# A change to a kernel

A Trainium2 kernel in raw Bass. Each change is traced through the code before it is run; then its result is given, and at the end why.

## The inputs

From the reference program:

~~~python
kernel_name = 'mk_macaron_d1_jaxref_r8_38d75e'
_drawn_inputs = setup_inputs
def setup_inputs(seed: int=0):
    np.random.seed(seed)
    _w = jnp.asarray
    def _L0_attn_setup():
        import jax, jax.numpy as jnp
        import numpy as np
        D_MODEL = 128
        Q_HEADS = 16
        KV_HEADS = 4
        HEAD_DIM = D_MODEL // Q_HEADS
        KV_DIM = HEAD_DIM * KV_HEADS
        GROUPS = Q_HEADS // KV_HEADS
        LN_EPS = 1e-05
        NEG_INF = -10000000000.0
        key = jax.random.key(seed)
        ks = jax.random.split(key, 6)
        b, n = (2, 256)
        def xavier(k, fan_in, fan_out):
            limit = np.sqrt(6.0 / (fan_in + fan_out)).astype(np.float32)
            return jax.random.uniform(k, (fan_in, fan_out), jnp.float32, -limit, limit)
        return {'x': jax.random.normal(ks[0], (b, n, D_MODEL), jnp.float32), 'Wq': xavier(ks[1], D_MODEL, D_MODEL), 'bq': jnp.zeros((D_MODEL,), jnp.float32), 'Wk': xavier(ks[2], D_MODEL, KV_DIM), 'bk': jnp.zeros((KV_DIM,), jnp.float32), 'Wv': xavier(ks[3], D_MODEL, KV_DIM), 'bv': jnp.zeros((KV_DIM,), jnp.float32), 'ln_g': jnp.ones((D_MODEL,), jnp.float32), 'ln_b': jnp.zeros((D_MODEL,), jnp.float32), 'Wo': xavier(ks[4], D_MODEL, D_MODEL), 'bo': jnp.zeros((D_MODEL,), jnp.float32)}
    _L0_attn_in = _L0_attn_setup()
    def _L0_ffn_setup():
        import jax, jax.numpy as jnp
        import numpy as np
        DIM = 128
        HIDDEN = 384
        SCALE = 1.0 / 127.0
        def _dequant(w_int, dtype):
            return w_int.astype(dtype) * jnp.asarray(SCALE, dtype)
        key = jax.random.key(seed)
        k_x, k_g, k_u, k_d = jax.random.split(key, 4)
        x = jax.random.normal(k_x, (4, 256, DIM), dtype=jnp.float32)
        w_gate = jax.random.randint(k_g, (HIDDEN, DIM), -127, 128, dtype=jnp.int32)
        w_up = jax.random.randint(k_u, (HIDDEN, DIM), -127, 128, dtype=jnp.int32)
        w_down = jax.random.randint(k_d, (DIM, HIDDEN), -127, 128, dtype=jnp.int32)
        return {'x': x, 'w_gate': w_gate, 'w_up': w_up, 'w_down': w_down}
    _L0_ffn_in = _L0_ffn_setup()
    _d = {'L0_attn_x': _L0_attn_in['x'], 'L0_attn_Wq': _L0_attn_in['Wq'], 'L0_attn_bq': _L0_attn_in['bq'], 'L0_attn_Wk': _L0_attn_in['Wk'], 'L0_attn_bk': _L0_attn_in['bk'], 'L0_attn_Wv': _L0_attn_in['Wv'], 'L0_attn_bv': _L0_attn_in['bv'], 'L0_attn_ln_g': _L0_attn_in['ln_g'], 'L0_attn_ln_b': _L0_attn_in['ln_b'], 'L0_attn_Wo': _L0_attn_in['Wo'], 'L0_attn_bo': _L0_attn_in['bo'], 'L0_ffn_w_gate': _L0_ffn_in['w_gate'], 'L0_ffn_w_up': _L0_ffn_in['w_up'], 'L0_ffn_w_down': _L0_ffn_in['w_down']}
    _x0 = _d['L0_attn_x']
    _d['L0_attn_x'] = jax.random.normal(jax.random.fold_in(jax.random.key(seed), 1), (8, 512, 128), dtype=_x0.dtype)
    del _x0
    return _d
def setup_inputs(seed=0):
    import zlib
    import numpy as np
    out = dict(_drawn_inputs(seed))
    spreads = {'L0_attn_bq': (0.0, 0.8),
     'L0_attn_bk': (0.0, 0.8),
     'L0_attn_bv': (0.0, 0.8),
     'L0_attn_ln_g': (1.0, 0.6),
     'L0_attn_ln_b': (0.0, 0.8),
     'L0_attn_bo': (0.0, 0.8)}
    factors = {'L0_attn_Wq': 8.0, 'L0_attn_Wk': 8.0, 'L0_attn_Wv': 8.0, 'L0_attn_Wo': 7.215}
    for name, (base, spread) in spreads.items():
        noise = np.random.default_rng([zlib.crc32(name.encode()), seed]).standard_normal(out[name].shape)
        drawn = base * np.exp(spread * noise) if base else spread * noise
        out[name] = jnp.asarray(drawn.astype(out[name].dtype))
    for name, factor in factors.items():
        out[name] = (out[name] * factor).astype(out[name].dtype)
    return out
~~~

## The kernel

This version passes the check below.

~~~python
from contextlib import ExitStack
import numpy as np
import concourse.bass as bass
from concourse import mybir
F32 = mybir.dt.float32
F16 = mybir.dt.float16
BF16 = mybir.dt.bfloat16
I32 = mybir.dt.int32
ALU = mybir.AluOpType
ACT = mybir.ActivationFunctionType
AX = mybir.AxisListType
P = 128
ENTRIES, TOKENS, D = 8, 512, 128
TILES = TOKENS // P
G, H, HD = 4, 4, 8
KB = 32
BLOCKS = TOKENS // KB
CHUNKS = 3
HIDDEN = CHUNKS * P
EPS = 1e-5
WSCALE = 2.0 ** -7
QSCALE = float(HD) ** -0.5
TANH_SCALE = 0.5 * 128.0 / 127.0
FFN_SCALE = 0.25 * (128.0 / 127.0) ** 3
MASKED = -1e30
PROBS_RING = 8
ADDED = 9
PACK = {}
_at = 0
for _name, _n in (("wqkv", G * P + 2 * P), ("wo", D), ("ln_b", P), ("bo", D),
                  ("bq", G), ("bk", 1), ("bv", 1), ("ln_g", 1), ("ident", P), ("mask_s", P), ("mask_t", P),
                  ("eye", KB), ("block", H * HD), ("low_q", 1), ("low_k", 1), ("neg_half", TILES), ("eps", TILES), ("minus_one", TILES), ("zero", 1)):
    PACK[_name] = (_at, _at + _n)
    _at += _n
PACKED = _at
SCORE_TILES = [(t, tuple(range(h, h + n))) for t in range(BLOCKS)
               for n in ((4 if t < 4 else 2 if t < 8 else 1),) for h in range(0, H, n)]
FIRST_HALF = sum(t < BLOCKS // 2 for t, _ in SCORE_TILES)
def spread(stage, pieces, start, end, cost=None):
    cost = cost or [1] * len(pieces)
    total, at, placed = sum(cost), 0, []
    for piece, c in zip(pieces, cost):
        placed.append((start + (end - start) * at / total, (stage,) + piece))
        at += c
    return placed
def timeline():
    placed = spread("S", [("keys", 0)] + [("queries", g) for g in range(G)] + [("values", 0)], *AT_PROJECTIONS)
    scores = spread("S", [("scores", s) for s in range(len(SCORE_TILES))], *AT_SCORES,
                    [KB * (t + 1) * len(heads) + 130 for t, heads in SCORE_TILES])
    placed += scores
    placed += [(scores[FIRST_HALF][0] - 1e-6, ("S", "maxima", 0)), (AT_SCORES[1], ("S", "maxima", 1))]
    probs = spread("P", [("probs", u) for u in range(BLOCKS)], *AT_PROBS,
                   [TOKENS - KB * u + 60 for u in range(BLOCKS)])
    placed += probs
    places = [at for at, _ in probs] + [AT_PROBS[1]] * 2
    placed += [(places[u + 1] + 1e-6, ("P", "mix", u)) for u in range(BLOCKS)]
    placed += [(at, ("B",) + piece) for at, piece in AT_BACK]
    placed += [(at, ("F",) + piece) for at, piece in AT_FRONT]
    return [item for _, item in sorted(placed, key=lambda x: x[0])]
AT_PROJECTIONS = (0.0, 0.07)
AT_SCORES = (0.11, 0.97)
AT_PROBS = (0.03, 0.95)
AT_BACK = [(0.04, ("sums", 0)), (0.10, ("turn_out", 0)), (0.14, ("stats", "inner")), (0.21, ("norm", "inner")),
           (0.24, ("turn", "inner")), (0.30, ("out_proj", 0)), (0.34, ("stats", "ln3")), (0.41, ("norm", "ln3")),
           (0.45, ("turn", "ln3")), (0.52, ("hidden", 0)), (0.55, ("gated", 0)), (0.59, ("parts", 0)),
           (0.60, ("hidden", 1)), (0.63, ("gated", 1)), (0.67, ("parts", 1)),
           (0.68, ("hidden", 2)), (0.71, ("gated", 2)), (0.75, ("parts", 2)), (0.85, ("down", 0))]
AT_FRONT = [(0.01, ("stats", "ln1")), (0.08, ("norm", "ln1")), (0.12, ("turn", "ln1")),
            (0.17, ("hidden", 0)), (0.20, ("gated", 0)), (0.25, ("parts", 0)),
            (0.26, ("hidden", 1)), (0.29, ("gated", 1)), (0.35, ("parts", 1)),
            (0.36, ("hidden", 2)), (0.39, ("gated", 2)), (0.44, ("parts", 2)), (0.55, ("down", 0)), (0.60, ("carry", 0)),
            (0.61, ("stats", "ln2")), (0.70, ("norm", "ln2")), (0.80, ("turn", "ln2"))]
def work_uses(item):
    stage, what, k = item
    n = {"keys": 1, "queries": 1, "values": 1, "scores": 1, "sums": 1, "turn_out": 2, "turn": 1,
         "hidden": 2, "down": 1, "out_proj": 1}.get(what, 0)
    return [(stage, what, k, j) for j in range(n)]
SCORE_BANKS, OTHER_BANKS = 2, 2
WORK = SCORE_BANKS + OTHER_BANKS
ST_BANKS = 3
STAGES = "FSPB"
NORM_ON_SCALAR = ("ln1", "ln2", "inner", "ln3")
TIMELINE = timeline()
USES = [u for item in TIMELINE for u in work_uses(item)]
SLOT = {u: i % SCORE_BANKS for i, u in enumerate(u for u in USES if u[1] == "scores")}
SLOT.update({u: SCORE_BANKS + i % OTHER_BANKS for i, u in enumerate(u for u in USES if u[1] != "scores")})
PER = {s: {stage: sum(1 for u in USES if SLOT[u] == s and u[0] == stage) for stage in STAGES}
       for s in range(WORK)}
UNITS = [(u, g, n) for u in range(BLOCKS) for n in (1 if TOKENS - KB * u > 256 else 2 if TOKENS - KB * u >= 128 else 4,)
         for g in range(0, G, n)]
assert len(UNITS) % ST_BANKS == 0
UNITS_UPTO = [sum(1 for v, _, _ in UNITS if v <= u) for u in range(BLOCKS)]
class Step:
    LEAD = {"F": 2, "S": 1, "P": 0, "B": -1}
    def __init__(self, b, parity):
        self.b, self.parity = b, parity
        self.before = {stage: b + lead for stage, lead in self.LEAD.items()}
        self.stages = STAGES
        if isinstance(b, int):
            self.stages = [stage for stage in STAGES if 0 <= self.before[stage] < ENTRIES]
            self.before = {stage: min(max(n, 0), ENTRIES) for stage, n in self.before.items()}
    def items(self):
        return [i for i in TIMELINE if i[0] in self.stages]
    def upto(self, stage, per, k):
        return self.before[stage] * per + k
    def work(self, use):
        s = SLOT[use]
        rank = sum(1 for u in USES[:USES.index(use) + 1] if SLOT[u] == s and u[0] in self.stages)
        return self.work_before(s) + rank
    def work_before(self, slot):
        if isinstance(self.b, int):
            return sum(n * PER[slot][stage] for stage, n in self.before.items())
        return self.b * sum(PER[slot].values()) + sum(PER[slot][stage] * lead for stage, lead in self.LEAD.items())
def wait_for(eng, sem, value):
    if not isinstance(value, int) or value > 0:
        eng.wait_ge(sem, value)
def macaron(nc, x, packed, wgu, wd, out):
    x_v = x.rearrange("e (i p) d -> e p i d", p=P)
    out_v = out.rearrange("e (i p) d -> e p i d", p=P)
    with ExitStack() as ctx:
        def sb(name, shape, dt=F32):
            return ctx.enter_context(nc.sbuf_tensor(name, [P] + shape, dt))
        def sem(name):
            return ctx.enter_context(nc.semaphore(name))
        params = sb("params", [PACKED])
        def par(name):
            a, z = PACK[name]
            return params[:, a:z]
        wgu_i = sb("wgu_i", [2 * HIDDEN], I32)
        wd_i = sb("wd_i", [HIDDEN], I32)
        wgu_s = sb("wgu_s", [2 * HIDDEN], F16)
        wd_s = sb("wd_s", [HIDDEN], F16)
        NQKV = G * P + 2 * P
        w_hi = sb("w_hi", [NQKV], F16)
        w_lo = sb("w_lo", [NQKV], F16)
        wo_g = sb("wo_g", [D])
        wo_hi = sb("wo_hi", [D], F16)
        wo_lo = sb("wo_lo", [D], F16)
        bo_all = sb("bo_all", [D])
        bq_s = sb("bq_s", [G])
        mask_s = sb("mask_s_b", [P], BF16)
        mask_t = sb("mask_t_b", [P], BF16)
        eye = sb("eye_b", [KB], BF16)
        ident = par("ident")
        WK, WV = G * P, G * P + P
        x_in = sb("x_in", [TILES, D])
        x_front = sb("x_front", [TILES, D])
        x_mid = sb("x_mid", [ENTRIES, TILES, D])
        x_att = sb("x_att", [TILES, D])
        y = sb("y", [TILES, D])
        ln = {}
        for name in ("ln1", "ln2", "inner", "ln3"):
            ln[name] = dict(
                bn=sb(f"{name}_bn", [TILES, 6]), mv=sb(f"{name}_mv", [TILES, 2]), rstd=sb(f"{name}_rstd", [TILES]),
                var=sb(f"{name}_var", [TILES]), s_var=sem(f"{name}_var_eps"),
                minus=sb(f"{name}_minus_rstd", [TILES]), s_minus=sem(f"{name}_minus_rstd_ready"),
                shift=sb(f"{name}_shift", [TILES]), s_shift=sem(f"{name}_shift_ready"),
                xn=sb(f"{name}_xn", [TILES, D]), hi=sb(f"{name}_hi", [TOKENS], F16), lo=sb(f"{name}_lo", [TOKENS], F16),
                s_bn=sem(f"{name}_tile_stats"), s_mv=sem(f"{name}_moments"), s_rstd=sem(f"{name}_rstd_ready"),
                s_xn=sem(f"{name}_normalised"), s_hi=sem(f"{name}_high_part"))
        gate = sb("gate", [1])
        attended = sb("attended", [TILES, D])
        ln["ln1"]["src"], ln["ln2"]["src"], ln["inner"]["src"], ln["ln3"]["src"] = x_in, x_front, attended, x_att
        ffn = {}
        for st in "FB":
            ffn[st] = dict(
                th=sb(f"{st}_th", [2, TOKENS]), a=sb(f"{st}_a", [2, TOKENS]), h=sb(f"{st}_h", [CHUNKS, TOKENS]),
                hi=sb(f"{st}_hhi", [CHUNKS, TOKENS], F16), lo=sb(f"{st}_hlo", [CHUNKS, TOKENS], F16),
                s_th=sem(f"{st}_tanh_ready"), s_hi=sem(f"{st}_hidden_high"), s_lo=sem(f"{st}_hidden_low"))
        q_hi = sb("q_hi", [2, TOKENS], F16)
        q_f = sb("q_f", [2, TOKENS])
        q_rows = sb("q_rows", [2, BLOCKS, G, KB], F16)
        k_rows = sb("k_rows", [TOKENS], F16)
        k_diag = sb("k_diag", [2, BLOCKS, H, KB], F16)
        v_turned = sb("v_turned", [TOKENS])
        v_diag = sb("v_diag", [2, BLOCKS, H * HD])
        m_all = sb("m_all", [2, H, 8])
        m_parts = sb("m_parts", [2, 2, KB], F16)
        m_turned = sb("m_turned", [2, 2, KB], F16)
        probs = sb("probs", [PROBS_RING, G, TOKENS])
        prob_sum = sb("prob_sum", [G, TOKENS])
        num_t = sb("num_t", [TOKENS])
        den_t = sb("den_t", [TOKENS])
        rden = sb("rden", [TILES * G * H])
        work = ctx.enter_context(nc.psum_tensor("work", [P, WORK, 512], F32))
        mix = ctx.enter_context(nc.psum_tensor("mix", [P, 512], F32))
        st_ps = ctx.enter_context(nc.psum_tensor("st_ps", [P, ST_BANKS, 512], F32))
        def bank(use):
            return work[:, SLOT[use], :]
        params_loaded, ints_loaded, x_loaded, y_free = sem("params_loaded"), sem("ints_loaded"), sem("x_loaded"), sem("y_free")
        weights_ready, wo_scaled, w_high, bias_product = sem("weights_ready"), sem("wo_scaled"), sem("w_high"), sem("bias_product")
        k_cleared = sem("k_diag_cleared")
        filled = [sem(f"work{s}_filled") for s in range(WORK)]
        drained = [sem(f"work{s}_drained") for s in range(WORK)]
        q_high, q_done, k_done, k_placed = sem("q_high"), sem("q_rows_ready"), sem("k_rows_ready"), sem("k_diag_ready")
        v_done = sem("v_diag_ready")
        m_high, m_split, m_turn, m_in_rows = sem("m_high"), sem("m_split"), sem("m_turned_ready"), sem("m_in_q_rows")
        st_filled, exp_done, mix_done, sum_done = sem("st_filled"), sem("exp_done"), sem("mix_done"), sem("prob_sum_done")
        num_out = sem("num_out")
        x_mid_done = sem("x_mid_done")
        SETUP = 9
        block = ctx.enter_context(nc.Block())
        def run(eng, piece):
            for b in range(-2, 1):
                step(eng, piece, Step(b, b % 2))
            with eng.Fori(1, 4, 2) as b:
                step(eng, piece, Step(b, 1))
                step(eng, piece, Step(b + 1, 0))
            for b in range(5, ENTRIES + 1):
                step(eng, piece, Step(b, b % 2))
        def st_tile(st, e, n, w):
            return st_ps[:, e % ST_BANKS, 0:n * w].rearrange("p (j w) -> p j w", w=w)
        def step(eng, piece, st):
            for item in st.items():
                piece(st, *item)
        def wait_drained(eng, st, use):
            eng.wait_ge(drained[SLOT[use]], st.work(use))
        def wait_filled(eng, st, use):
            eng.wait_ge(filled[SLOT[use]], st.work(use))
        @block.sync
        def _(sp):
            sp.dma_start(x_in[:, :, :], x_v[0]).then_inc(x_loaded, 16)
            sp.dma_start(params[:, :], packed).then_inc(params_loaded, 16)
            sp.dma_start(wgu_i[:, :], wgu).then_inc(ints_loaded, 16)
            sp.dma_start(wd_i[:, :], wd).then_inc(ints_loaded, 16)
            def piece(st, stage, what, k):
                if (stage, what) == ("F", "down") and (not isinstance(st.b, int) or st.b + 3 < ENTRIES):
                    wait_drained(sp, st, (stage, what, k, 0))
                    sp.dma_start(x_in[:, :, :], x_v[bass.ds(st.b + 3, 1)].rearrange("a p i d -> p (a i) d")
                                 ).then_inc(x_loaded, 16)
                if what == "maxima":
                    sp.wait_ge(m_turn, st.upto("S", 2, k + 1))
                    for g in range(G):
                        for part in range(2):
                            row = 3 * HD + part
                            sp.dma_start(
                                q_rows[row:row + 3 * KB + 1:KB, 1 - st.parity, 8 * k:8 * k + 8, g, :],
                                m_turned[KB * g:KB * g + KB, k, part, :]).then_inc(m_in_rows, 16)
                if (stage, what) == ("B", "down"):
                    wait_drained(sp, st, (stage, what, k, 0))
                    sp.dma_start(out_v[bass.ds(st.b - 1, 1)].rearrange("a p i d -> p (a i) d"), y[:, :, :]
                                 ).then_inc(y_free, 16)
            run(sp, piece)
            sp.wait_ge(y_free, 16 + 16 * ENTRIES)
        @block.tensor
        def _(pe):
            mm = nc.tensor.matmul
            pe.wait_ge(params_loaded, 16)
            mm(mix[:, 0:D], par("ln_b"), par("wo"), start=True, stop=True).then_inc(bias_product, 1)
            pe.wait_ge(weights_ready, SETUP)
            pe.wait_ge(k_cleared, 1)
            def begin(st, use):
                wait_for(pe, drained[SLOT[use]], st.work(use) - 1)
                return bank(use)
            def turn_tiles(st, use, src):
                ps = begin(st, use)
                for i in range(TILES):
                    last = nc.tensor.transpose(ps[:, P * i:P * i + P], src[:, P * i:P * i + P], ident)
                last.then_inc(filled[SLOT[use]], 1)
            def three_passes(ps, w_a, w_b, x_a, x_b, start):
                mm(ps, w_a, x_a, start=start, stop=False, skip_group_check=True)
                mm(ps, w_a, x_b, start=False, stop=False, skip_group_check=True)
                return mm(ps, w_b, x_a, start=False, stop=True, skip_group_check=True)
            def piece(st, stage, what, k):
                uses = work_uses((stage, what, k))
                if what in ("keys", "queries", "values"):
                    x2 = ln["ln2"]
                    a = {"keys": WK, "queries": P * k, "values": WV}[what]
                    if what == "keys":
                        s = SLOT[("F", "turn", "ln2", 0)]
                        pe.wait_ge(drained[s], st.work_before(s))
                    ps = begin(st, uses[0])
                    three_passes(ps, w_hi[:, a:a + P], w_lo[:, a:a + P], x2["hi"][:, :], x2["lo"][:, :], True
                                 ).then_inc(filled[SLOT[uses[0]]], 1)
                elif what == "scores":
                    t, heads = SCORE_TILES[k]
                    n = KB * (t + 1)
                    if k == 0:
                        pe.wait_ge(q_done, st.upto("S", G, G))
                        pe.wait_ge(k_placed, st.upto("S", 1, 1))
                    ps = begin(st, uses[0])
                    for j, h in enumerate(heads):
                        mm(ps[:, n * j:n * j + n], q_rows[:, 1 - st.parity, t, :, :], k_diag[:, 1 - st.parity, 0:t + 1, h, :],
                           start=(j == 0), stop=False, skip_group_check=True)
                    diag = ps[:, 0:n * len(heads)].rearrange("p (j n) -> p j n", n=n)[:, :, n - KB:n]
                    mm(diag, mask_s[:, :], eye[:, :].unsqueeze(1).to_broadcast([P, len(heads), KB]),
                       start=False, stop=True, skip_group_check=True).then_inc(filled[SLOT[uses[0]]], 1)
                elif what == "probs":
                    if k == 0:
                        pe.wait_ge(m_in_rows, st.upto("P", 2 * 2 * G * 16, 2 * 2 * G * 16))
                    w = TOKENS - KB * k
                    for e, (u, g, n) in enumerate(UNITS):
                        if u != k:
                            continue
                        wait_for(pe, exp_done, st.upto("P", len(UNITS), e + 1 - ST_BANKS))
                        o = st_tile(st, e, n, w)
                        for j in range(n):
                            mm(o[:, j, :], k_diag[:, st.parity, u, :, :], q_rows[:, st.parity, u:BLOCKS, g + j, :],
                               start=(j == 0), stop=False, skip_group_check=True)
                        mm(o[:, :, 0:KB], mask_t[:, :], eye[:, :].unsqueeze(1).to_broadcast([P, n, KB]),
                           start=False, stop=True, skip_group_check=True).then_inc(st_filled, 1)
                elif what == "mix":
                    w = TOKENS - KB * k
                    pe.wait_ge(exp_done, st.upto("P", len(UNITS), UNITS_UPTO[k]))
                    if k == 0:
                        pe.wait_ge(v_done, st.upto("P", 1, 1))
                        wait_for(pe, num_out, st.upto("P", 1, 0))
                    for g in range(G):
                        last = mm(mix[KB * g:KB * g + KB, KB * k:TOKENS], v_diag[:, st.parity, k, :], probs[:, k % PROBS_RING, g, 0:w],
                                  start=(k == 0), stop=(k == BLOCKS - 1), skip_group_check=True)
                    last.then_inc(mix_done, 1)
                elif what == "sums":
                    pe.wait_ge(sum_done, st.upto("B", ADDED, ADDED))
                    ps = begin(st, uses[0])
                    for g in range(G):
                        mm(ps[KB * g:KB * g + KB, :], par("block"), prob_sum[:, g, :], start=True, stop=False,
                           skip_group_check=True)
                    for u in range(ADDED, BLOCKS):
                        for g in range(G):
                            last = mm(ps[KB * g:KB * g + KB, KB * u:TOKENS], par("block"),
                                      probs[:, u % PROBS_RING, g, 0:TOKENS - KB * u], start=False, stop=(u == BLOCKS - 1),
                                      skip_group_check=True)
                    last.then_inc(filled[SLOT[uses[0]]], 1)
                elif what == "turn_out":
                    pe.wait_ge(num_out, st.upto("B", 1, 1))
                    turn_tiles(st, uses[0], num_t)
                    wait_drained(pe, st, ("B", "sums", 0, 0))
                    turn_tiles(st, uses[1], den_t)
                elif what == "turn":
                    L = ln[k]
                    pe.wait_ge(L["s_xn"], st.upto(stage, 1, 1))
                    turn_tiles(st, uses[0], L["xn"][:, :, :].rearrange("p i d -> p (i d)"))
                elif what == "hidden":
                    L, F = ln["ln1" if stage == "F" else "ln3"], ffn[stage]
                    if k == 0:
                        wait_low(st, "ln1" if stage == "F" else "ln3")
                    for j in range(2):
                        ps = begin(st, uses[j])
                        w = wgu_s[:, HIDDEN * j + P * k:HIDDEN * j + P * k + P]
                        mm(ps, w, L["hi"][:, :], start=True, stop=False)
                        mm(ps, w, L["lo"][:, :], start=False, stop=True).then_inc(filled[SLOT[uses[j]]], 1)
                elif what == "down":
                    F = ffn[stage]
                    pe.wait_ge(F["s_lo"], st.upto(stage, CHUNKS, CHUNKS))
                    ps = begin(st, uses[0])
                    for i in range(TILES):
                        for c in range(CHUNKS):
                            for part in ("hi", "lo"):
                                first, stop = (i == 0 and c == 0 and part == "hi"), (c == CHUNKS - 1 and part == "lo")
                                last = mm(ps[:, P * i:P * i + P], F[part][:, c, P * i:P * i + P], wd_s[:, P * c:P * c + P],
                                          start=first, stop=stop, skip_group_check=True)
                    last.then_inc(filled[SLOT[uses[0]]], 1)
                elif what == "out_proj":
                    L = ln["inner"]
                    wait_low(st, "inner")
                    ps = begin(st, uses[0])
                    for i in range(TILES):
                        o, t = ps[:, P * i:P * i + P], slice(P * i, P * i + P)
                        mm(o, L["hi"][:, t], wo_hi[:, :], start=(i == 0), stop=False, skip_group_check=True)
                        mm(o, L["hi"][:, t], wo_lo[:, :], start=False, stop=False, skip_group_check=True)
                        last = mm(o, L["lo"][:, t], wo_hi[:, :], start=False, stop=True, skip_group_check=True)
                    last.then_inc(filled[SLOT[uses[0]]], 1)
            def wait_low(st, name):
                wait_drained(pe, st, ("F" if name == "ln1" else "B", "turn", name, 0))
            run(pe, piece)
        @block.scalar
        def _(act):
            activate = nc.scalar.activation
            act.wait_ge(weights_ready, SETUP)
            def piece(st, stage, what, k):
                uses = work_uses((stage, what, k))
                if what in ("keys", "queries"):
                    if what == "keys":
                        i, scale, bias = 0, 1.0, par("bk")
                        wait_for(act, q_done, st.upto("S", G, 0))
                    else:
                        i, scale, bias = (k + 1) % 2, QSCALE, bq_s[:, k:k + 1]
                        if k == 1:
                            act.wait_ge(k_done, st.upto("S", 1, 1))
                        elif k > 1:
                            act.wait_ge(q_done, st.upto("S", G, k - 1))
                    wait_filled(act, st, uses[0])
                    activate(q_hi[:, i, :], bank(uses[0]), ACT.Identity, bias=bias, scale=scale).then_inc(q_high, 1)
                    activate(q_f[:, i, :], bank(uses[0]), ACT.Identity, bias=bias, scale=scale
                             ).then_inc(drained[SLOT[uses[0]]], 1)
                elif what == "values":
                    wait_filled(act, st, uses[0])
                    activate(v_turned[:, :], bank(uses[0]), ACT.Identity, bias=par("bv")).then_inc(drained[SLOT[uses[0]]], 1)
                elif what == "probs":
                    w = TOKENS - KB * k
                    wait_for(act, mix_done, st.upto("P", BLOCKS, k + 1 - PROBS_RING))
                    if k >= PROBS_RING:
                        act.wait_ge(sum_done, st.upto("P", ADDED, min(max(k + 1 - PROBS_RING, 2), ADDED)))
                    elif k == 0:
                        wait_for(act, sum_done, st.upto("P", ADDED, 0))
                    for e, (u, g, n) in enumerate(UNITS):
                        if u != k:
                            continue
                        act.wait_ge(st_filled, st.upto("P", len(UNITS), e + 1))
                        activate(probs[:, k % PROBS_RING, g:g + n, 0:w], st_tile(st, e, n, w), ACT.Exp
                                 ).then_inc(exp_done, 1)
                elif what == "norm" and k in NORM_ON_SCALAR:
                    L = ln[k]
                    act.wait_ge(L["s_shift"], st.upto(stage, 1, 1))
                    for i in range(TILES):
                        last = activate(L["xn"][:, i, :], L["src"][:, i, :], ACT.Identity, bias=L["shift"][:, i:i + 1],
                                        scale=L["rstd"][:, i:i + 1])
                    last.then_inc(L["s_xn"], 1)
                elif what == "sums":
                    act.wait_ge(mix_done, st.upto("B", BLOCKS, BLOCKS))
                    nc.scalar.copy(num_t[:, :], mix[:, :]).then_inc(num_out, 1)
                    wait_filled(act, st, uses[0])
                    nc.scalar.copy(den_t[:, :], bank(uses[0])).then_inc(drained[SLOT[uses[0]]], 1)
                elif what == "turn":
                    wait_filled(act, st, uses[0])
                    nc.scalar.copy(ln[k]["hi"][:, :], bank(uses[0])).then_inc(ln[k]["s_hi"], 1)
                elif what == "hidden":
                    F = ffn[stage]
                    wait_filled(act, st, uses[0])
                    activate(F["th"][:, k % 2, :], bank(uses[0]), ACT.Tanh, scale=TANH_SCALE).then_inc(F["s_th"], 1)
                elif what == "parts":
                    F = ffn[stage]
                    wait_drained(act, st, (stage, "hidden", k, 1))
                    nc.scalar.copy(F["hi"][:, k, :], F["h"][:, k, :]).then_inc(F["s_hi"], 1)
            run(act, piece)
        @block.vector
        def _(dve):
            v = nc.vector
            dve.wait_ge(params_loaded, 16)
            v.tensor_copy(w_hi[:, :], par("wqkv")).then_inc(w_high, 1)
            v.tensor_scalar(wo_g[:, :], par("wo"), par("ln_g"), None, ALU.mult).then_inc(wo_scaled, 1)
            v.tensor_copy(mask_s[:, :], par("mask_s")).then_inc(weights_ready, 1)
            v.tensor_copy(mask_t[:, :], par("mask_t")).then_inc(weights_ready, 1)
            v.tensor_copy(eye[:, :], par("eye")).then_inc(weights_ready, 1)
            v.tensor_scalar(bq_s[:, :], par("bq"), QSCALE, None, ALU.mult).then_inc(weights_ready, 1)
            dve.wait_ge(w_high, 1)
            v.tensor_tensor(w_lo[:, :], par("wqkv"), w_hi[:, :], ALU.subtract).then_inc(weights_ready, 1)
            dve.wait_ge(wo_scaled, 1)
            v.tensor_copy(wo_hi[:, :], wo_g[:, :]).then_inc(w_high, 1)
            dve.wait_ge(w_high, 2)
            v.tensor_tensor(wo_lo[:, :], wo_g[:, :], wo_hi[:, :], ALU.subtract).then_inc(weights_ready, 1)
            dve.wait_ge(bias_product, 1)
            v.tensor_tensor(bo_all[:, :], mix[:, 0:D], par("bo"), ALU.add).then_inc(weights_ready, 1)
            dve.wait_ge(ints_loaded, 32)
            v.tensor_scalar(wgu_s[:, :], wgu_i[:, :], WSCALE, None, ALU.mult).then_inc(weights_ready, 1)
            v.tensor_scalar(wd_s[:, :], wd_i[:, :], WSCALE, None, ALU.mult).then_inc(weights_ready, 1)
            dve.wait_ge(weights_ready, SETUP)
            dve.wait_ge(k_cleared, 1)
            def piece(st, stage, what, k):
                uses = work_uses((stage, what, k))
                if what in ("keys", "queries"):
                    wait_drained(dve, st, uses[0])
                    i = 0 if what == "keys" else (k + 1) % 2
                    o, low, s = ((k_rows[:, :].rearrange("p (u c) -> p u c", c=KB), par("low_k"), k_done)
                                 if what == "keys" else (q_rows[:, 1 - st.parity, :, k, :], par("low_q"), q_done))
                    v.scalar_tensor_tensor(out=o, in0=q_hi[:, i, :].rearrange("p (u c) -> p u c", c=KB), scalar=low,
                                           in1=q_f[:, i, :].rearrange("p (u c) -> p u c", c=KB),
                                           op0=ALU.mult, op1=ALU.add).then_inc(s, 1)
                if what == "keys":
                    dve.wait_ge(k_done, st.upto("S", 1, 1))
                    for h in range(H):
                        r = slice(KB * h, KB * h + KB)
                        last = v.tensor_copy(k_diag[r, 1 - st.parity, :, h, :], k_rows[r, :].rearrange("p (u c) -> p u c", c=KB))
                    last.then_inc(k_placed, 1)
                elif what == "values":
                    wait_drained(dve, st, uses[0])
                    v.transpose(v_diag[:, 1 - st.parity, :, :].rearrange("p u c -> p (u c)"), v_turned[:, :]).then_inc(v_done, 1)
                elif what == "scores":
                    t, heads = SCORE_TILES[k]
                    n, nh = KB * (t + 1), len(heads)
                    wait_filled(dve, st, uses[0])
                    v.tensor_reduce(m_all[:, t // 8, heads[0]:heads[0] + nh, t % 8],
                                    bank(uses[0])[:, 0:n * nh].rearrange("p (j n) -> p j n", n=n), AX.X, ALU.max
                                    ).then_inc(drained[SLOT[uses[0]]], 1)
                elif what == "maxima":
                    last_tile = (FIRST_HALF if k == 0 else len(SCORE_TILES)) - 1
                    wait_drained(dve, st, ("S", "scores", last_tile, 0))
                    m = m_all[:, k, :, :].rearrange("p h t -> p (h t)")
                    v.tensor_copy(m_parts[:, k, 0, :], m).then_inc(m_high, 1)
                    dve.wait_ge(m_high, st.upto("S", 2, k + 1))
                    v.tensor_tensor(m_parts[:, k, 1, :], m, m_parts[:, k, 0, :], ALU.subtract).then_inc(m_split, 1)
                    dve.wait_ge(m_split, st.upto("S", 2, k + 1))
                    wait_for(dve, m_in_rows, st.upto("S", 4 * G * 16, 0))
                    v.transpose(m_turned[:, k, :, :].rearrange("p a c -> p (a c)"),
                                m_parts[:, k, :, :].rearrange("p a c -> p (a c)")).then_inc(m_turn, 1)
                elif what == "carry":
                    dve.wait_ge(drained[SLOT[("F", "down", 0, 0)]], st.work(("F", "down", 0, 0)))
                    v.tensor_tensor(entry(x_mid, st.b + 2), x_front[:, :, :],
                                    bo_all[:, :].unsqueeze(1).to_broadcast([P, TILES, D]), ALU.add).then_inc(x_mid_done, 1)
                elif what == "turn_out":
                    wait_filled(dve, st, uses[1])
                    v.reciprocal(rden[:, :], bank(uses[1]).rearrange("p (c d) -> p c d", d=HD)[:, :, 0]
                                 ).then_inc(drained[SLOT[uses[1]]], 1)
                    wait_drained(dve, st, uses[1])
                    v.tensor_tensor(attended[:, :, :].rearrange("p i (c d) -> p (i c) d", d=HD),
                                    bank(uses[0]).rearrange("p (c d) -> p c d", d=HD),
                                    rden[:, :].unsqueeze(2).to_broadcast([P, TILES * G * H, HD]), ALU.mult
                                    ).then_inc(drained[SLOT[uses[0]]], 1)
                elif what == "stats":
                    L = ln[k]
                    if k == "ln1":
                        dve.wait_ge(x_loaded, st.upto("F", 16, 16))
                    else:
                        wait_drained(dve, st, {"ln2": ("F", "down", 0, 0), "inner": ("B", "turn_out", 0, 0),
                                               "ln3": ("B", "out_proj", 0, 0)}[k])
                    for i in range(TILES):
                        v.bn_stats(L["bn"][:, i, :], L["src"][:, i, :]).then_inc(L["s_bn"], 1)
                    dve.wait_ge(L["s_bn"], st.upto(stage, TILES, TILES))
                    v.memset(gate[:, :], 0.0)
                    for i in range(TILES):
                        v.bn_aggr(L["mv"][:, i, :], L["bn"][:, i, :]).then_inc(L["s_mv"], 1)
                elif what == "norm" and k not in NORM_ON_SCALAR:
                    L = ln[k]
                    dve.wait_ge(L["s_rstd"], st.upto(stage, 1, 1))
                    for i in range(TILES):
                        last = v.tensor_scalar(L["xn"][:, i, :], L["src"][:, i, :], L["mv"][:, i, 0:1], L["rstd"][:, i:i + 1],
                                               ALU.subtract, ALU.mult)
                    last.then_inc(L["s_xn"], 1)
                elif what == "turn":
                    L = ln[k]
                    dve.wait_ge(L["s_hi"], st.upto(stage, 1, 1))
                    v.tensor_tensor(L["lo"][:, :], bank(uses[0]), L["hi"][:, :], ALU.subtract
                                    ).then_inc(drained[SLOT[uses[0]]], 1)
                elif what == "gated":
                    uses = work_uses((stage, "hidden", k))
                    F = ffn[stage]
                    dve.wait_ge(F["s_th"], st.upto(stage, CHUNKS, k + 1))
                    v.scalar_tensor_tensor(out=F["a"][:, k % 2, :], in0=F["th"][:, k % 2, :], scalar=1.0, in1=bank(uses[0]),
                                           op0=ALU.add, op1=ALU.mult).then_inc(drained[SLOT[uses[0]]], 1)
                    wait_filled(dve, st, uses[1])
                    wait_drained(dve, st, uses[0])
                    v.tensor_tensor(F["h"][:, k, :], F["a"][:, k % 2, :], bank(uses[1]), ALU.mult
                                    ).then_inc(drained[SLOT[uses[1]]], 1)
                elif what == "down":
                    wait_filled(dve, st, uses[0])
                    if stage == "B":
                        dve.wait_ge(y_free, 16 + st.upto("B", 16, 0))
                    else:
                        wait_for(dve, x_mid_done, st.upto("F", 1, 0))
                    o, res = (x_front, x_in) if stage == "F" else (y, x_att)
                    v.scalar_tensor_tensor(out=flat(o), in0=bank(uses[0]), scalar=FFN_SCALE, in1=flat(res),
                                           op0=ALU.mult, op1=ALU.add).then_inc(drained[SLOT[uses[0]]], 1)
                elif what == "out_proj":
                    wait_filled(dve, st, uses[0])
                    dve.wait_ge(x_mid_done, st.upto("B", 1, 1))
                    v.tensor_tensor(x_att[:, :, :], bank(uses[0]).rearrange("p (i d) -> p i d", d=D), entry(x_mid, st.b - 1),
                                    ALU.add).then_inc(drained[SLOT[uses[0]]], 1)
            def entry(t, e):
                return t[:, e] if isinstance(e, int) else t[:, bass.ds(e, 1)].rearrange("p e i d -> p (e i) d")
            def flat(t):
                return t[:, :, :].rearrange("p i d -> p (i d)")
            run(dve, piece)
        @block.gpsimd
        def _(pool):
            g_ = nc.gpsimd
            g_.memset(k_diag[:, :, :, :, :], 0.0).then_inc(k_cleared, 1)
            g_.memset(y[:, 0, 0:1], 0.0).then_inc(y_free, 16)
            pool.wait_ge(weights_ready, SETUP)
            def piece(st, stage, what, k):
                uses = work_uses((stage, what, k))
                if what == "mix" and k < ADDED:
                    w = TOKENS - KB * k
                    pool.wait_ge(exp_done, st.upto("P", len(UNITS), UNITS_UPTO[k]))
                    e = probs[:, k % PROBS_RING, :, 0:w]
                    if k == 0:
                        if "B" in st.stages:
                            wait_filled(pool, st, ("B", "sums", 0, 0))
                        g_.tensor_tensor(prob_sum[:, :, 0:KB], e[:, :, 0:KB],
                                         par("zero").unsqueeze(2).to_broadcast([P, G, KB]), ALU.add).then_inc(sum_done, 1)
                    elif k == 1:
                        g_.tensor_tensor(prob_sum[:, :, KB:TOKENS], probs[:, 0, :, KB:TOKENS], e, ALU.add).then_inc(sum_done, 1)
                    else:
                        pool.wait_ge(sum_done, st.upto("P", ADDED, k))
                        o = prob_sum[:, :, KB * k:TOKENS]
                        g_.tensor_tensor(o, o, e, ALU.add).then_inc(sum_done, 1)
                elif what == "stats":
                    L = ln[k]
                    pool.wait_ge(L["s_mv"], st.upto(stage, TILES, TILES))
                    g_.tensor_tensor(L["var"][:, :], L["mv"][:, :, 1], par("eps"), ALU.add).then_inc(L["s_var"], 1)
                    pool.wait_ge(L["s_var"], st.upto(stage, 1, 1))
                    g_.tensor_tensor(L["rstd"][:, :], L["var"][:, :], par("neg_half"), ALU.pow).then_inc(L["s_rstd"], 1)
                    if k in NORM_ON_SCALAR:
                        pool.wait_ge(L["s_rstd"], st.upto(stage, 1, 1))
                        g_.tensor_tensor(L["minus"][:, :], L["rstd"][:, :], par("minus_one"), ALU.mult).then_inc(L["s_minus"], 1)
                        pool.wait_ge(L["s_minus"], st.upto(stage, 1, 1))
                        g_.tensor_tensor(L["shift"][:, :], L["mv"][:, :, 0], L["minus"][:, :], ALU.mult).then_inc(L["s_shift"], 1)
                elif what == "parts":
                    F = ffn[stage]
                    pool.wait_ge(F["s_hi"], st.upto(stage, CHUNKS, k + 1))
                    g_.tensor_tensor(F["lo"][:, k, :], F["h"][:, k, :], F["hi"][:, k, :], ALU.subtract).then_inc(F["s_lo"], 1)
            run(pool, piece)
    return nc
def layout(inputs):
    f = {n[len("L0_attn_"):]: np.asarray(a) for n, a in inputs.items() if n.startswith("L0_attn_")}
    one = np.float32
    def rows(w, keep):
        o = np.zeros(w.shape[:-2] + (H, 4, HD), one)
        for slot in range(3):
            o[..., slot, :] = w
        return o.reshape(keep + (-1,))
    wq, wk = rows(f["Wq"].reshape(D, G, H, HD), (D,)), rows(f["Wk"].reshape(D, H, HD), (D,))
    bq = rows(f["bq"].reshape(G, H, HD), (G,)).T
    wv, bv = np.zeros((D, H, H, HD), one), np.zeros((H, H, HD), one)
    for h in range(H):
        wv[:, h, h], bv[h, h] = f["Wv"][:, HD * h:HD * h + HD], f["bv"][HD * h:HD * h + HD]
    bk = rows(f["bk"].reshape(H, HD), ())
    bk = bk.reshape(H, 4, HD)
    bk[:, 3, 0:2] = -1.0
    row = np.arange(P)
    slot = (row // HD) % 4
    a, k = np.arange(P)[:, None], np.arange(P)[None, :] % KB
    cols = {
        "wqkv": np.concatenate([wq, wk, wv.reshape(D, P)], 1), "wo": f["Wo"], "ln_b": np.repeat(f["ln_b"][:, None], P, 1),
        "bo": np.repeat(f["bo"][None], P, 0), "bv": bv.reshape(P, 1), "bq": bq, "bk": bk.reshape(P, 1),
        "ln_g": f["ln_g"][:, None], "ident": np.eye(P, dtype=one),
        "mask_s": np.where((a < KB) & (a > k), one(MASKED), one(0)),
        "mask_t": np.where((a < KB) & (a < k), one(MASKED), one(0)),
        "eye": np.eye(P, KB, dtype=one), "block": (row[:, None] // KB == np.arange(H * HD)[None] // HD).astype(one),
        "low_q": np.where(slot == 2, one(-1), one(0))[:, None], "low_k": np.where(slot == 1, one(-1), one(0))[:, None],
        "neg_half": np.full((P, TILES), -0.5, one), "eps": np.full((P, TILES), EPS, one),
        "minus_one": np.full((P, TILES), -1, one), "zero": np.zeros((P, 1), one),
    }
    packed = np.empty((P, PACKED), one)
    for name, (lo, hi) in PACK.items():
        packed[:, lo:hi] = cols[name]
    wg, wu, wd = (np.asarray(inputs["L0_ffn_" + n]) for n in ("w_gate", "w_up", "w_down"))
    wgu = np.ascontiguousarray(np.concatenate([wg, wu], 0).T)
    wd = np.ascontiguousarray(wd.T.reshape(CHUNKS, P, D).transpose(1, 0, 2).reshape(P, HIDDEN))
    return np.ascontiguousarray(f["x"]), packed, wgu, wd
def kernel(**inputs):
    import concourse.bacc as bacc
    from concourse.bass_utils import run_bass_kernel_spmd
    nc = bacc.Bacc("TRN2", target_bir_lowering=False, num_devices=1)
    arrays, args = {}, []
    for name, a in zip(("x", "packed", "wgu", "wd"), layout(inputs)):
        arrays[name] = a
        args.append(nc.dram_tensor(name, a.shape, mybir.dt.from_np(a.dtype), kind="ExternalInput").ap())
    out = nc.dram_tensor("out", (ENTRIES, TOKENS, D), F32, kind="ExternalOutput").ap()
    macaron(nc, *args, out)
    r = run_bass_kernel_spmd(nc, [arrays], core_ids=[0])
    return r.results[0]["out"]
~~~

## The check

Each version is built for the chip and then run in the instruction-level simulator with its race detector on. The run must end, and the outputs must be finite and agree with the reference within bounds. A version can fail by a data race, a semaphore race, a deadlock, NaN or inf, wrong values, a read of memory that it has not written, or a refusal by the build. The simulator fills memory that was never written with NaN and refuses most reads of bytes that still belong to an earlier tile.

## Change 1, to the kernel above

~~~diff
--- before.py
+++ after.py
@@ -62,13 +62,13 @@
 AT_PROBS = (0.03, 0.95)
 AT_BACK = [(0.04, ("sums", 0)), (0.10, ("turn_out", 0)), (0.14, ("stats", "inner")), (0.21, ("norm", "inner")),
            (0.24, ("turn", "inner")), (0.30, ("out_proj", 0)), (0.34, ("stats", "ln3")), (0.41, ("norm", "ln3")),
-           (0.45, ("turn", "ln3")), (0.52, ("hidden", 0)), (0.55, ("gated", 0)), (0.59, ("parts", 0)),
-           (0.60, ("hidden", 1)), (0.63, ("gated", 1)), (0.67, ("parts", 1)),
-           (0.68, ("hidden", 2)), (0.71, ("gated", 2)), (0.75, ("parts", 2)), (0.85, ("down", 0))]
+           (0.45, ("turn", "ln3")), (0.52, ("hidden", 0)), (0.55, ("gated", 0)),
+           (0.60, ("hidden", 1)), (0.63, ("gated", 1)),
+           (0.68, ("hidden", 2)), (0.71, ("gated", 2)), (0.85, ("down", 0))]
 AT_FRONT = [(0.01, ("stats", "ln1")), (0.08, ("norm", "ln1")), (0.12, ("turn", "ln1")),
-            (0.17, ("hidden", 0)), (0.20, ("gated", 0)), (0.25, ("parts", 0)),
-            (0.26, ("hidden", 1)), (0.29, ("gated", 1)), (0.35, ("parts", 1)),
-            (0.36, ("hidden", 2)), (0.39, ("gated", 2)), (0.44, ("parts", 2)), (0.55, ("down", 0)), (0.60, ("carry", 0)),
+            (0.17, ("hidden", 0)), (0.20, ("gated", 0)),
+            (0.26, ("hidden", 1)), (0.29, ("gated", 1)),
+            (0.36, ("hidden", 2)), (0.39, ("gated", 2)), (0.55, ("down", 0)), (0.60, ("carry", 0)),
             (0.61, ("stats", "ln2")), (0.70, ("norm", "ln2")), (0.80, ("turn", "ln2"))]
 def work_uses(item):
     stage, what, k = item
@@ -76,6 +76,8 @@
          "hidden": 2, "down": 1, "out_proj": 1}.get(what, 0)
     return [(stage, what, k, j) for j in range(n)]
 SCORE_BANKS, OTHER_BANKS = 2, 2
+UP_ON_GPSIMD = (("F", 0), ("F", 1), ("F", 2), ("B", 0), ("B", 1), ("B", 2))
+UPS = {stage: [k for s, k in UP_ON_GPSIMD if s == stage] for stage in "FB"}
 WORK = SCORE_BANKS + OTHER_BANKS
 ST_BANKS = 3
 STAGES = "FSPB"
@@ -129,7 +131,7 @@
         wgu_i = sb("wgu_i", [2 * HIDDEN], I32)
         wd_i = sb("wd_i", [HIDDEN], I32)
         wgu_s = sb("wgu_s", [2 * HIDDEN], F16)
-        wd_s = sb("wd_s", [HIDDEN], F16)
+        wd_s = sb("wd_s", [HIDDEN])
         NQKV = G * P + 2 * P
         w_hi = sb("w_hi", [NQKV], F16)
         w_lo = sb("w_lo", [NQKV], F16)
@@ -165,8 +167,8 @@
         for st in "FB":
             ffn[st] = dict(
                 th=sb(f"{st}_th", [2, TOKENS]), a=sb(f"{st}_a", [2, TOKENS]), h=sb(f"{st}_h", [CHUNKS, TOKENS]),
-                hi=sb(f"{st}_hhi", [CHUNKS, TOKENS], F16), lo=sb(f"{st}_hlo", [CHUNKS, TOKENS], F16),
-                s_th=sem(f"{st}_tanh_ready"), s_hi=sem(f"{st}_hidden_high"), s_lo=sem(f"{st}_hidden_low"))
+                up=sb(f"{st}_up", [2, TOKENS]), s_h=sem(f"{st}_hidden_ready"),
+                s_th=sem(f"{st}_tanh_ready"))
         q_hi = sb("q_hi", [2, TOKENS], F16)
         q_f = sb("q_f", [2, TOKENS])
         q_rows = sb("q_rows", [2, BLOCKS, G, KB], F16)
@@ -217,6 +219,8 @@
             eng.wait_ge(drained[SLOT[use]], st.work(use))
         def wait_filled(eng, st, use):
             eng.wait_ge(filled[SLOT[use]], st.work(use))
+        def entry(t, e):
+            return t[:, e] if isinstance(e, int) else t[:, bass.ds(e, 1)].rearrange("p e i d -> p (e i) d")
         @block.sync
         def _(sp):
             sp.dma_start(x_in[:, :, :], x_v[0]).then_inc(x_loaded, 16)
@@ -341,14 +345,17 @@
                         mm(ps, w, L["lo"][:, :], start=False, stop=True).then_inc(filled[SLOT[uses[j]]], 1)
                 elif what == "down":
                     F = ffn[stage]
-                    pe.wait_ge(F["s_lo"], st.upto(stage, CHUNKS, CHUNKS))
+                    n = len(UPS[stage])
+                    if n:
+                        pe.wait_ge(F["s_h"], st.upto(stage, n, n))
+                    if n < CHUNKS:
+                        k_last = max(c for c in range(CHUNKS) if c not in UPS[stage])
+                        wait_drained(pe, st, (stage, "hidden", k_last, 1))
                     ps = begin(st, uses[0])
                     for i in range(TILES):
                         for c in range(CHUNKS):
-                            for part in ("hi", "lo"):
-                                first, stop = (i == 0 and c == 0 and part == "hi"), (c == CHUNKS - 1 and part == "lo")
-                                last = mm(ps[:, P * i:P * i + P], F[part][:, c, P * i:P * i + P], wd_s[:, P * c:P * c + P],
-                                          start=first, stop=stop, skip_group_check=True)
+                            last = mm(ps[:, P * i:P * i + P], F["h"][:, c, P * i:P * i + P], wd_s[:, P * c:P * c + P],
+                                      start=(i == 0 and c == 0), stop=(c == CHUNKS - 1), skip_group_check=True)
                     last.then_inc(filled[SLOT[uses[0]]], 1)
                 elif what == "out_proj":
                     L = ln["inner"]
@@ -418,10 +425,11 @@
                     F = ffn[stage]
                     wait_filled(act, st, uses[0])
                     activate(F["th"][:, k % 2, :], bank(uses[0]), ACT.Tanh, scale=TANH_SCALE).then_inc(F["s_th"], 1)
-                elif what == "parts":
-                    F = ffn[stage]
-                    wait_drained(act, st, (stage, "hidden", k, 1))
-                    nc.scalar.copy(F["hi"][:, k, :], F["h"][:, k, :]).then_inc(F["s_hi"], 1)
+                    if (stage, k) in UP_ON_GPSIMD:
+                        i = UPS[stage].index(k)
+                        wait_filled(act, st, uses[1])
+                        wait_for(act, F["s_h"], st.upto(stage, len(UPS[stage]), i - 1))
+                        nc.scalar.copy(F["up"][:, i % 2, :], bank(uses[1])).then_inc(drained[SLOT[uses[1]]], 1)
             run(act, piece)
         @block.vector
         def _(dve):
@@ -483,10 +491,6 @@
                     wait_for(dve, m_in_rows, st.upto("S", 4 * G * 16, 0))
                     v.transpose(m_turned[:, k, :, :].rearrange("p a c -> p (a c)"),
                                 m_parts[:, k, :, :].rearrange("p a c -> p (a c)")).then_inc(m_turn, 1)
-                elif what == "carry":
-                    dve.wait_ge(drained[SLOT[("F", "down", 0, 0)]], st.work(("F", "down", 0, 0)))
-                    v.tensor_tensor(entry(x_mid, st.b + 2), x_front[:, :, :],
-                                    bo_all[:, :].unsqueeze(1).to_broadcast([P, TILES, D]), ALU.add).then_inc(x_mid_done, 1)
                 elif what == "turn_out":
                     wait_filled(dve, st, uses[1])
                     v.reciprocal(rden[:, :], bank(uses[1]).rearrange("p (c d) -> p c d", d=HD)[:, :, 0]
@@ -527,10 +531,11 @@
                     dve.wait_ge(F["s_th"], st.upto(stage, CHUNKS, k + 1))
                     v.scalar_tensor_tensor(out=F["a"][:, k % 2, :], in0=F["th"][:, k % 2, :], scalar=1.0, in1=bank(uses[0]),
                                            op0=ALU.add, op1=ALU.mult).then_inc(drained[SLOT[uses[0]]], 1)
-                    wait_filled(dve, st, uses[1])
-                    wait_drained(dve, st, uses[0])
-                    v.tensor_tensor(F["h"][:, k, :], F["a"][:, k % 2, :], bank(uses[1]), ALU.mult
-                                    ).then_inc(drained[SLOT[uses[1]]], 1)
+                    if (stage, k) not in UP_ON_GPSIMD:
+                        wait_filled(dve, st, uses[1])
+                        wait_drained(dve, st, uses[0])
+                        v.tensor_tensor(F["h"][:, k, :], F["a"][:, k % 2, :], bank(uses[1]), ALU.mult
+                                        ).then_inc(drained[SLOT[uses[1]]], 1)
                 elif what == "down":
                     wait_filled(dve, st, uses[0])
                     if stage == "B":
@@ -545,8 +550,6 @@
                     dve.wait_ge(x_mid_done, st.upto("B", 1, 1))
                     v.tensor_tensor(x_att[:, :, :], bank(uses[0]).rearrange("p (i d) -> p i d", d=D), entry(x_mid, st.b - 1),
                                     ALU.add).then_inc(drained[SLOT[uses[0]]], 1)
-            def entry(t, e):
-                return t[:, e] if isinstance(e, int) else t[:, bass.ds(e, 1)].rearrange("p e i d -> p (e i) d")
             def flat(t):
                 return t[:, :, :].rearrange("p i d -> p (i d)")
             run(dve, piece)
@@ -584,10 +587,16 @@
                         g_.tensor_tensor(L["minus"][:, :], L["rstd"][:, :], par("minus_one"), ALU.mult).then_inc(L["s_minus"], 1)
                         pool.wait_ge(L["s_minus"], st.upto(stage, 1, 1))
                         g_.tensor_tensor(L["shift"][:, :], L["mv"][:, :, 0], L["minus"][:, :], ALU.mult).then_inc(L["s_shift"], 1)
-                elif what == "parts":
+                elif what == "gated" and (stage, k) in UP_ON_GPSIMD:
                     F = ffn[stage]
-                    pool.wait_ge(F["s_hi"], st.upto(stage, CHUNKS, k + 1))
-                    g_.tensor_tensor(F["lo"][:, k, :], F["h"][:, k, :], F["hi"][:, k, :], ALU.subtract).then_inc(F["s_lo"], 1)
+                    for j in range(2):
+                        wait_drained(pool, st, (stage, "hidden", k, j))
+                    g_.tensor_tensor(F["h"][:, k, :], F["a"][:, k % 2, :], F["up"][:, UPS[stage].index(k) % 2, :], ALU.mult
+                                     ).then_inc(F["s_h"], 1)
+                elif what == "carry":
+                    wait_drained(pool, st, ("F", "down", 0, 0))
+                    g_.tensor_tensor(entry(x_mid, st.b + 2), x_front[:, :, :],
+                                     bo_all[:, :].unsqueeze(1).to_broadcast([P, TILES, D]), ALU.add).then_inc(x_mid_done, 1)
             run(pool, piece)
     return nc
 def layout(inputs):
~~~

### Trace

1. The diff in order.
- `AT_BACK` and `AT_FRONT` lose all `parts` items.
- `UP_ON_GPSIMD` names all six (stage, chunk) pairs, so `UPS` is [0, 1, 2] for F and for B.
- `wd_s` becomes float32, `[128, 384]`.
- `ffn` loses `hi`, `lo`, `s_hi` and `s_lo`. It gains `up` `[2, 512]` float32 and semaphore `s_h`.
- `entry` moves to the outer scope.
- PE `down` waits on `s_h` and makes one fp32 matmul per (i, c).
- ACT `hidden` also copies the up bank to `up[i % 2]` and increments that bank's `drained`.
- DVE `carry` goes, and DVE `gated` stops after writing `a[k % 2]`.
- Pool `gated` computes `h = a * up` and increments `s_h`. Pool also takes `carry`.

2. Space and operands. Per partition, the removed parts were 2 stages x 2 tensors x 3072 = 12288 bytes. The added `up` is 2 x 4096 = 8192, and `wd_s` grows by 768, so SBUF shrinks. The down product has float32 on both sides (`F["h"]` and `wd_s`), 128 x 128 each, output 128 columns in one bank. `wd_s` is still written by `v.tensor_scalar(wd_s..., WSCALE...)` before `weights_ready` reaches 9. Pool's new instructions touch only `a`, `up`, `h`, `x_front`, `bo_all` and `x_mid`, all SBUF, so the rule that GpSimd has no PSUM port is kept.

3. Accumulation in `down`. `start` is true only at i=0, c=0. The other column groups find their bits cleared and overwrite at c=0, then add at c=1 and 2. The values are right.

4. Does any wait on a removed semaphore remain? `s_hi` is now read only through `L["s_hi"]` in `turn`, which belongs to `ln` and not to `ffn`. `s_lo` has no reader. Nothing is stranded.

5. `carry` on Pool. `wait_drained(pool, st, ("F","down",0,0))` covers the DVE write of `x_front`. `bo_all` is covered by `pool.wait_ge(weights_ready, SETUP)`. The next DVE overwrite of `x_front` has `wait_for(dve, x_mid_done, st.upto("F", 1, 0))`, and the reader in `out_proj` waits for `x_mid_done` at its entry's count. These four accesses are ordered.

6. Two engines increment the `drained` semaphores. Can an ACT increment stand in for a DVE one? Each slot is refilled only after `begin` waits for `work - 1`, and each drain follows its fill. Increments of one slot are therefore serial, and the rank still identifies the use.

7. The `up` ring, with n = 3 and c earlier entries in that stage:
- i=0 writes `up[0]` and waits for 3c-1.
- i=1 writes `up[1]` and waits for 3c.
- i=2 writes `up[0]` and waits for 3c+1, which is Pool's chunk 0 of this entry.

For i=0 the last reader of `up[0]` was the previous entry's chunk 2, count 3c, so the wait is one short. PE `down` of the previous entry waited for `s_h` at 3c before issuing, and PE issues this entry's `hidden` later in order. ACT's `wait_filled` therefore inherits that order, and the ring holds.

One oddity is in stage B at b=1 inside `Fori`. The value (b-1)*3 - 1 is -1 there. `wait_for` skips only plain integers, so a wait for at least -1 is emitted. The Trainium skill does not say how a negative target compares.

8. The `th` ring. Tanh 2 writes `th[0]`; is DVE's chunk 0 read of it over? Hidden 1's two PE fills take both non-score slots, so one of them needs the hidden 0 gate bank's successor chain, drained by DVE's `gated` 0. With one other-stage use between (B `turn`, slot p), hidden 0 has p, q and hidden 1 has q, p. If B is inactive, hidden 1 j=1 waits directly on hidden 0 j=0. If B is active, its `turn` does so. PE issues hidden 2 later, so `th` is safe.

9. The `a` ring. The writer is DVE: `out=F["a"][:, k % 2, :]`. Its only wait is `dve.wait_ge(F["s_th"], st.upto(stage, CHUNKS, k + 1))`. The reader used to be DVE itself, with `drained` incremented after the product. The reader is now Pool: `g_.tensor_tensor(F["h"][:, k, :], F["a"][:, k % 2, :], ...)`, which signals `s_h`. Chunk 2 rewrites `a[0]`, which Pool reads for chunk 0. Does anything make DVE's chunk 2 follow `s_h` = 3c+1?

Take the first step, b=-2, F only, c=0:
- ACT: tanh 0 (`s_th` 1), copy 0, no wait.
- ACT: tanh 1 (`s_th` 2), copy 1, target 0, so no wait.
- ACT: tanh 2 (`s_th` 3). Only after it does ACT wait for `s_h` at 1, then copy 2.
- DVE `gated` 2 waits for `s_th` at 3, which the tanh gave before ACT's wait on `s_h`. It then writes `a[0]`.
- Pool `gated` 0 waits for both hidden 0 drains and reads `a[0]`. Its completion is known only through `s_h` = 1.

10. Could PE carry the order? Hidden 2's banks wait for drains of hidden 1 or of a B use between. The hidden 1 up bank is drained by copy 1, whose target is 3c+0. The gate bank is drained by DVE. Neither implies 3c+1. PE's own wait on `s_h` is in `down`, at 0.55, after `gated` 2 at 0.39.

11. Could another Pool signal carry it in a full step, say b=1? After Pool's F `gated` 0 at 0.20 come mixes 1, 2 (about 0.22, 0.31), F `gated` 1 and B `stats` ln3 (0.34).
- `sum_done` is awaited by ACT at probs 0 and from probs 8 on (about 0.67), and by PE in `sums` at 0.04.
- `s_shift` for ln3 is awaited by ACT at 0.41, after tanh 2 at 0.36.
- `x_mid_done` waits concern earlier entries.

None reaches DVE before 0.39. For stage B the span is 0.55 to 0.71. Probs 8 asks only for mix 1, from before 0.55. ACT's ln2 norm is at 0.70, after tanh 2 at 0.68. That is open too.

12. Does chunk 0 of the next entry have the same gap? PE `down` waits for all three `s_h` counts, and the next `hidden` follows in PE order, so `a[0]` and `a[1]` are free there. `h` is likewise free, as PE finishes matmuls in order. The gap is chunk 2 over chunk 0 only.

13. Is there a cycle? ACT's wait for 3c+1 in hidden 2 needs Pool `gated` 0, which needs copy 0 and DVE `gated` 0, both earlier in the timeline. No cycle forms.

14. Weighing. The firm fault is the write-after-read on `a[0]` in both F and B, present from the first entry. ACT's tanh and copy spacing may usually let Pool finish in time, so values could come out right, yet no semaphore orders the accesses. The negative wait target is a lesser risk. The forecast is a data race on `F_a`, between DVE's chunk 2 write and Pool's chunk 0 read.

Verdict before the run: it fails with a data race (chance of passing: 13 in 100).

### Result

The version failed with a data race.

~~~text
RaceCondition: Single-core race (core 0)
WRITE(F_a) without proper synchronization with prior op READ(F_a) which is Pool instruction #12, but this WRITE is only synchronized with Pool instructions through #11.
Prior Instruction I-7088 :  PL TensorTensor wait:S[work3_drained]>=2 out=[dt.float32@F_h_set:[[1536, 128], [1, 512]]] in=[dt.float32@F_a_set:[[1024, 128], [1, 512]], dt.float32@F_up_set:[[1024, 128], [1, 512]]] op=AluOpType.mult  update:S[F_hidden_ready]++1
Current Instruction I-5677 : DVE TensorScalarPtr wait:S[F_tanh_ready]>=3 out=[dt.float32@F_a_set:[[1024, 128], [1, 512]]] in=[dt.float32@F_th_set:[[1024, 128], [1, 512]], 1, dt.float32@work_set+1024:[[2048, 128], [1, 512]]] op0=AluOpType.add reverse0=False op1=AluOpType.mult reverse1=False apply_transpose=False is_tensor_scalar_addr=False is_scalar_tensor_tensor=True is_tensor_tensor_scan=False negate_second_output=False  update:S[work2_drained]++1
~~~

## Trying a fix

Step 9 found this: Pool instruction #12, `F_hidden_ready` unseen, reads `a[0]` for chunk 0; the DVE write, holding only `F_tanh_ready` 3, is ordered through Pool #11. DVE `gated` needs `s_h` at 3c+1 for chunk 2. The ACT target -1 of step 7 becomes 3c.

~~~diff
--- before.py
+++ after.py
@@ -429,5 +429,5 @@
                         i = UPS[stage].index(k)
                         wait_filled(act, st, uses[1])
-                        wait_for(act, F["s_h"], st.upto(stage, len(UPS[stage]), i - 1))
+                        wait_for(act, F["s_h"], st.upto(stage, len(UPS[stage]), max(i - 1, 0)))
                         nc.scalar.copy(F["up"][:, i % 2, :], bank(uses[1])).then_inc(drained[SLOT[uses[1]]], 1)
             run(act, piece)
@@ -530,4 +530,5 @@
                     F = ffn[stage]
                     dve.wait_ge(F["s_th"], st.upto(stage, CHUNKS, k + 1))
+                    wait_for(dve, F["s_h"], st.upto(stage, len(UPS[stage]), sum(c <= k - 2 for c in UPS[stage])))
                     v.scalar_tensor_tensor(out=F["a"][:, k % 2, :], in0=F["th"][:, k % 2, :], scalar=1.0, in1=bank(uses[0]),
                                            op0=ALU.add, op1=ALU.mult).then_inc(drained[SLOT[uses[0]]], 1)
~~~

DVE now waits for 3c, 3c and 3c+1, so every earlier Pool read of the `a` half is finished in both stages. Pool `gated` 0 needs only earlier timeline items, so no cycle should form. The ACT change removes the negative target in the loop and covers the last reader of `up[0]`. The remaining risk is a second race hidden behind this one, perhaps around Pool `carry` or the shared `drained` counts; the traced orders make that unlikely. Chance of passing: 87 in 100.

The patched version passed the check.

The pass confirms that the wait for 3c+1 closes the race on `a[0]`, and that no cycle or second race was hidden behind it; the patched version was not run on a chip. It cures the fault. DVE's chunk 2 write can no longer overlap Pool's chunk 0 product. The ACT hunk was never tested alone, so its need is not proven. A third slice of `a` was another place to mend, if SBUF had room for it.

## Why change 1 failed

The rule is the checker's: a write must be ordered after the completion of every earlier read of the same bytes. The Trainium skill's architecture page also calls unsynchronised access to the same memory a real hazard. In the passing kernel DVE did the product itself, and its increment of `drained` gated PE's next fill of that bank. A late Pool read would take chunk 2's values on a chip (not run).

The trace in hindsight. The forecast of a data race on `F_a` was right, and step 9 decided it. Steps 10 and 11 properly closed the indirect routes.

The B half of the race was never reported, since the message stops at F; the patched version puts the wait in both stages. Step 7's negative target of -1 was not reached, as the failure came in the first step. The patched version no longer has that target, so no run shows how it compares. Step 14's remark on usual timing is a guess.

To carry over. When the reader of a two-deep ring moves to another engine, find a wait on the writer's path that can pass only once the new reader has completed, whether directly or through other engines. A wait that a third engine makes after it has signalled the writer adds nothing to that signal.
